# A change to a kernel

A Trainium2 kernel in raw Bass. Each change is traced through the code before it is run; then its result is given, and at the end why.

## The inputs

The reference program's inputs, by name, type and shape:

~~~text
L0_attn_x: float32 [8, 512, 128]
L0_attn_ln_g: float32 [128]
L0_attn_ln_b: float32 [128]
L0_attn_Wq: float32 [128, 128]
L0_attn_bq: float32 [128]
L0_attn_Wk: float32 [128, 128]
L0_attn_bk: float32 [128]
L0_attn_Wv: float32 [128, 128]
L0_attn_bv: float32 [128]
L0_attn_Wp: float32 [128, 128]
L0_attn_Wo: float32 [128, 128]
L0_attn_bo: float32 [128]
L0_attn_u_bias: float32 [16, 8]
L0_attn_v_bias: float32 [16, 8]
L0_ffn_rW: float32 [128, 8]
L0_ffn_rb: float32 [8]
L0_ffn_W1: float32 [8, 128, 512]
L0_ffn_b1: float32 [8, 512]
L0_ffn_W2: float32 [8, 512, 128]
L0_ffn_b2: float32 [8, 128]
L0_ffn_sW1: float32 [2, 128, 512]
L0_ffn_sb1: float32 [2, 512]
L0_ffn_sW2: float32 [2, 512, 128]
L0_ffn_sb2: float32 [2, 128]
L0_c: float32 [8, 128]
L0_wmod: float32 [128, 768]
L1_attn_Wq: float32 [128, 128]
L1_attn_Wk: float32 [128, 128]
L1_attn_Wv: float32 [128, 128]
L1_attn_Wo: float32 [128, 128]
L1_attn_lq1: float32 [8]
L1_attn_lk1: float32 [8]
L1_attn_lq2: float32 [8]
L1_attn_lk2: float32 [8]
L1_ffn_router_w: float32 [8, 128]
L1_ffn_router_b: float32 [8]
L1_ffn_w1: float32 [8, 128, 512]
L1_ffn_b1: float32 [8, 512]
L1_ffn_w2: float32 [8, 512, 128]
L1_ffn_b2: float32 [8, 128]
L1_ffn_gamma: float32 [128]
L1_ffn_beta: float32 [128]
L1_c: float32 [8, 128]
L1_wmod: float32 [128, 768]
~~~

## The kernel

This version passes the check below. Parts that the changes do not touch are left out, as marked.

~~~python
import math
from contextlib import ExitStack
import concourse.bass as bass
from concourse import mybir
F32 = mybir.dt.float32
BF16 = mybir.dt.bfloat16
ALU = mybir.AluOpType
ACT = mybir.ActivationFunctionType
AX_X = mybir.AxisListType.X
P = 128
B = 8
S = 512
D = 128
NB = S // P
HG = 4
GH = 4
DH = 8
NG = B * HG
PARTS = 6
KC = PARTS * DH
KM = 96
# ... lines 22 to 26 left out
HC = HID // P
NE = 8
NSH = 2
AW = S + 2
SCALE = DH ** -0.5
# ... lines 32 to 38 left out
def build(nc, a, out):
    with ExitStack() as ctx:
        def sb(name, shape, dt=F32, scope=ctx):
            return scope.enter_context(nc.sbuf_tensor(name, shape, dt))
        def sem(name):
            return ctx.enter_context(nc.semaphore(name))
# ... lines 45 to 63 left out
        identb = sb("identb", [P, P], BF16)
        masks = sb("masks", [P, 4 * P + 1], BF16)
        mask_t_low, mask_low, mask_up = masks[:, 0:P], masks[:, 2 * P:3 * P], masks[:, 3 * P:4 * P + 1]
# ... lines 67 to 103 left out
        out_bank = ctx.enter_context(nc.psum_tensor("outsum", [P, S], F32))
        bank = [pairs[i // 2][:, (i % 2) * S:(i % 2 + 1) * S] for i in range(6)] + [turn_bank, out_bank]
# ... lines 106 to 153 left out
        def setup_v(v):
# ... lines 155 to 220 left out
            src = wpt
            for i in range(3):
# ... lines 223 to 227 left out
                src = wp_rest
# ... lines 229 to 231 left out
        def setup_a(act):
            act.wait_ge(load_const, 16 * len(const_loads))
            nc.scalar.activation(silu_a[:, :], ct[:, :, :].rearrange("p l b -> p (l b)"), ACT.Exp,
                                 scale=-1.0).then_inc(setup_act, 1)
# ... lines 236 to 238 left out
        def setup_t(pe):
            pe.wait_ge(load_const, 16 * len(const_loads))
            pe.wait_ge(setup_dve, sat(S_DVE, "silu"))
            for layer in range(2):
                for m in range(6):
                    c0 = (layer * 6 + m) * B
                    mm = nc.tensor.matmul(bank[0][:, c0:c0 + B], wmod[:, layer, m * P:(m + 1) * P],
# ... lines 246 to 282 left out
        def load_q_stack(sp, dst, src, done):
            row = 0
            for part, copies in Q_RUNS:
                sp.dma_start(dst[row:row + copies * DH].rearrange("k h n -> k (h n)"),
                             src[part].unsqueeze(0).broadcast_to([copies, DH, GH * S])).then_inc(done, 16)
                row += copies * DH
        def load_k_stack(sp, dst, src, done):
            row = 0
            for run in K_RUNS:
                sp.dma_start(dst[row:row + run * DH].rearrange("k h n -> k (h n)"),
                             src[0:run].rearrange("i d n -> (i d) n")).then_inc(done, 16)
# ... lines 294 to 300 left out
            def at(self, value):
                return value + self.credit
# ... lines 303 to 306 left out
            def at(self, step, b):
                return self.credit * (b + 1) + self.steps.index(step) + 1
        class Layernorm:
# ... lines 310 to 314 left out
            def mean(self, src, pe_steps):
                nc.tensor.matmul(self.stat[:, :], mean_w[:, :], src[:, :], start=True, stop=True).then_inc(pe_steps.sem, 1)
# ... lines 317 to 327 left out
            def exp(self, act, tag, b, act_steps):
                act.wait_ge(act_steps.sem, act_steps.at(f"{tag}_log", b))
                nc.scalar.activation(self.rstd[:, :], self.log_var[:, :], ACT.Exp, scale=-0.5).then_inc(act_steps.sem, 1)
# ... lines 331 to 333 left out
            def center(self, v, tag, b, src, pe_steps, dve_steps):
                v.wait_ge(pe_steps.sem, pe_steps.at(f"{tag}_mean", b))
                nc.vector.tensor_tensor(self.centered[:, :], src[:, :], self.stat[:, :], ALU.subtract).then_inc(dve_steps.sem, 1)
            def norm(self, v, tag, b, act_steps, dve_steps):
                v.wait_ge(act_steps.sem, act_steps.at(f"{tag}_rstd", b))
                nc.vector.tensor_tensor(self.normed[:, :], self.centered[:, :], self.rstd[:, :], ALU.mult).then_inc(dve_steps.sem, 1)
            def affine(self, v, tag, b, dst, mul, add, dve_steps):
                v.wait_ge(dve_steps.sem, dve_steps.at(f"{tag}_norm", b))
                nc.vector.tensor_scalar(dst[:, :], self.normed[:, :], mul, add, ALU.mult, ALU.add).then_inc(dve_steps.sem, 1)
        ln0 = Layernorm("ln0_", bank[6])
        ln1 = Layernorm("ln1_", bank[7])
        def split_part(queue, eng, i, src, parts, remainder, steps, tag, b):
            if i:
                src = remainder
                queue.wait_ge(steps.sem, steps.at(f"{tag}_r{i}", b))
            eng.tensor_tensor(parts[i][:, :], src[:, :], ones_col[:, :].broadcast_to([P, S]), ALU.mult).then_inc(steps.sem, 1)
            if i < 2:
                queue.wait_ge(steps.sem, steps.at(f"{tag}_{i + 1}", b))
                eng.tensor_tensor(remainder[:, :], src[:, :], parts[i][:, :], ALU.subtract).then_inc(steps.sem, 1)
# ... lines 353 to 432 left out
        def proj_v(v):
# ... lines 434 to 444 left out
            def biases(b):
                v.wait_ge(p2_pe.sem, p2_pe.at("q", b))
                ve.tensor_scalar(qu[:, :], bank[0][:, :], qu_bias[:, :], SCALE, ALU.add, ALU.mult).then_inc(p2_dve.sem, 1)
                v.wait_ge(p2_pool.sem, p2_pool.at("qv_3", b - 1))
                ve.tensor_scalar(qv[:, :], bank[0][:, :], qv_bias[:, :], SCALE, ALU.add, ALU.mult).then_inc(p2_dve.sem, 1)
# ... lines 450 to 453 left out
                ve.tensor_tensor(edge_prod[:, 0:S - 1], qu[:, 0:S - 1], kt[:, 1:S], ALU.mult).then_inc(p2_dve.sem, 1)
# ... lines 455 to 495 left out
        def proj_pool(g):
            def split_weights(e, count):
# ... lines 498 to 501 left out
                for i, (hi_e, lo_e, whole_e) in enumerate((up_parts, down_parts)):
                    nc.gpsimd.tensor_tensor(hi_e, whole_e, ones, ALU.mult).then_inc(weight_parts.sem, 1)
# ... lines 504 to 515 left out
        def proj_a(act):
            def values(b):
                act.wait_ge(v_stored.sem, v_stored.at(32 * b))
                act.wait_ge(p2_pe.sem, p2_pe.at("v_t", b))
                nc.scalar.activation(vt[:, :], bank[2][:, :], ACT.Identity, bias=col["bv"]).then_inc(p2_act.sem, 1)
                act.wait_ge(p2_pe.sem, p2_pe.at("v_x", b))
                for t in range(NB):
                    last = nc.scalar.copy(vx[:, :, t, :, 0:DH],
                                          bank[3][:, t * P:(t + 1) * P].rearrange("p (g h d) -> p g h d", g=HG, h=GH))
                last.then_inc(p2_act.sem, 1)
            def edges(b):
                act.wait_ge(edge_stored.sem, edge_stored.at(16 * b))
                act.wait_ge(p2_pe.sem, p2_pe.at("edge", b))
                nc.scalar.copy(edge[:, 0:S - 1], bank[5][:, 0:S - 1]).then_inc(p2_act.sem, 1)
# ... lines 530 to 552 left out
        def proj_t(pe):
            def turn(b):
                pe.wait_ge(x_loaded.sem, x_loaded.at(16 * (b + 1)))
                pe.wait_ge(p0_dve.sem, p0_dve.at("x_t", b - 1))
                for t in range(NB):
                    mm = nc.tensor.transpose(bank[4][:, t * P:(t + 1) * P], x_tok[:, t, :], ident[:, :])
                mm.then_inc(p0_pe.sem, 1)
# ... lines 560 to 570 left out
            def project_v(b):
                pe.wait_ge(p2_act.sem, p2_act.at("v_x", b - 1))
                nc.tensor.matmul(bank[2][:, :], w0[:, 2 * P:3 * P], xn[:, :], start=True, stop=True).then_inc(p2_pe.sem, 1)
                for t in range(NB):
                    nc.tensor.matmul(bank[3][:, t * P:(t + 1) * P], xn[:, t * P:(t + 1) * P], w0[:, 3 * P:4 * P],
                                     start=True, stop=False)
                    mm = nc.tensor.matmul(bank[3][:, t * P:(t + 1) * P], ones_row[:, :], rows[:, 0:P],
                                          start=False, stop=True)
                mm.then_inc(p2_pe.sem, 1)
# ... lines 580 to 607 left out
        def layer0_heads():
# ... lines 609 to 613 left out
            RING = 21
# ... lines 615 to 637 left out
            def first(g):
# ... lines 639 to 687 left out
            def pair_free(pe, g, idx, rotates):
                at, group = idx - 3, g
                while True:
                    if at < 0:
                        at, group = at + RING, group - 1
# ... lines 693 to 696 left out
                if kind == "score":
                    pe.wait_ge(exp_done.sem, exp_done.at(UNITS0 * group + n + 1))
                else:
                    pe.wait_ge(rot_used.sem, rot_used.at(2 * (GH * (group + 1) + n) + 2))
            def pe_rotate(pe, n, r, par, h, pair):
                if h == 0:
                    pe.wait_ge(pos_loaded[par].sem, pos_loaded[par].at(2 * LOAD_DMAS * (r + 1)))
                for k in range(2):
                    mm = nc.tensor.matmul(pair[:, k * S:(k + 1) * S], wps[par][:, h, k * P:(k + 1) * P], qvs[par][:, h, :],
                                          start=True, stop=True)
                mm.then_inc(rot_ready.sem, 1)
            def turn_block(g, s, jb):
                ib, h = s // GH, s % GH
# ... lines 710 to 713 left out
            def pe_unit(pe, g, r, par, s, rotates):
                ib, h = s // GH, s % GH
                i0 = ib * P
# ... lines 717 to 750 left out
                nc.tensor.matmul(up_ap, lo_up, pe_hi[:, i0:S], start=False, stop=False, skip_group_check=True)
                nc.tensor.matmul(pair[:, S - P:S], identb[:, :], mask_low, start=False, stop=True, skip_group_check=True)
                n_up = P + 1 if ib < NB - 1 else P
                nc.tensor.matmul(pair[:, S:S + n_up], identb[:, :], mask_up[:, 0:n_up], start=False, stop=True,
                                 skip_group_check=True).then_inc(score_ready.sem, 1)
            def pe_turn(pe, g, s):
                pe.wait_ge(diag_added.sem, diag_added.at(UNITS0 * g + s + 1))
                turn_free(pe, g, s)
                for jb in range(NB):
                    mm = turn_block(g, s, jb)
                mm.then_inc(turned.sem, 1)
# ... lines 762 to 764 left out
            def pe_pv(pe, g, r, par, ib):
                pe.wait_ge(kept.sem, kept.at(UNITS0 * g + GH * (ib + 1)))
                if ib == 0:
                    pe.wait_ge(val_loaded[par].sem, val_loaded[par].at(16 * (r + 1)))
                    pe.wait_ge(out_copied.sem, out_copied.at(g))
                for jb in range(NB):
                    for h in range(GH):
                        mm = nc.tensor.matmul(out_bank[32 * h:32 * h + 32, ib * P:(ib + 1) * P], val[par][:, jb, h, :],
                                              prob_t[ib % 2][:, h, jb, :], start=(jb == 0), stop=(jb == NB - 1),
                                              skip_group_check=True)
                mm.then_inc(pv_done.sem, 1)
            def pe_group(pe, g, r, par, nxt):
                for s in range(UNITS0):
# ... lines 778 to 783 left out
                    if s == LAG and not first(g):
# ... lines 785 to 787 left out
            def pe_all(pe):
# ... lines 789 to 794 left out
                with pe.Fori(1, NG // 2 - 1) as r:
# ... lines 796 to 804 left out
            def dve_rotation(v, n, h, pair):
                for k, (dst, table) in enumerate(((rot_c, rot_cos), (rot_s, rot_sin))):
# ... lines 807 to 809 left out
                    nc.vector.tensor_tensor(dst[h % 2][:, :], pair[:, k * S:(k + 1) * S], table[:, :],
                                            ALU.mult).then_inc(rot_used.sem, 1)
            def dve_max(v, g, par, s):
                ib = s // GH
# ... lines 814 to 817 left out
                nc.vector.tensor_reduce(neg_max[par][:, s:s + 1], pair[:, S - (ib + 1) * P:2 * S - ib * P], AX_X,
                                        ALU.max, negate=True).then_inc(max_done.sem, 1)
            def dve_diag(v, g, s):
                i0 = (s // GH) * P
                v.wait_ge(exp_done.sem, exp_done.at(UNITS0 * g + s + 1))
                nc.vector.tensor_tensor(prob[s % 4][:, i0:i0 + P], prob[s % 4][:, i0:i0 + P],
                                        prob[s % 4][:, i0 + P:i0 + 2 * P], ALU.add).then_inc(diag_added.sem, 1)
# ... lines 825 to 828 left out
            def dve_out(v, g):
                v.wait_ge(pv_done.sem, pv_done.at(NB * (g + 1)))
                v.wait_ge(out_stored.sem, out_stored.at(16 * g))
                nc.vector.tensor_copy(out_sb[:, :], out_bank[:, :]).then_inc(out_copied.sem, 1)
            def dve_group(v, g, par, nxt):
                for t in range(UNITS0):
                    if t == NM_SLOT and not first(g):
# ... lines 836 to 841 left out
                    if t == LAG + 1 and not first(g):
# ... lines 843 to 846 left out
            def dve_all(v):
# ... lines 848 to 856 left out
                with v.Fori(1, NG // 2 - 1) as r:
# ... lines 858 to 879 left out
            def pool_group(g, group, nxt):
# ... lines 881 to 883 left out
            def pool_all(g):
# ... lines 885 to 893 left out
                with g.Fori(1, NG // 2 - 1) as r:
# ... lines 895 to 898 left out
            def act_exp(act, g, par, s):
                ib = s // GH
# ... lines 901 to 903 left out
                nc.scalar.activation(prob[s % 4][:, :], pair[:, S - (ib + 1) * P:2 * S - ib * P], ACT.Exp,
                                     bias=neg_max[par][:, s:s + 1]).then_inc(exp_done.sem, 1)
            def act_keep(act, g, s):
                ib, h = s // GH, s % GH
                act.wait_ge(turned.sem, turned.at(UNITS0 * g + s + 1))
                act.wait_ge(pv_done.sem, pv_done.at(NB * g + ib - 1))
                nc.scalar.copy(prob_t[ib % 2][:, h].rearrange("p b n -> p (b n)"), turn_bank[:, :]).then_inc(kept.sem, 1)
# ... lines 911 to 916 left out
            def act_all(act):
                act_group(act, 0, 0)
                act_group(act, 1, 1)
                with act.Fori(1, NG // 2) as r:
# ... lines 921 to 980 left out
        def three_stages(eng, stage1, stage2, both):
            stage1(0)
            both(0, 1, None)
            with eng.Fori(1, B - 1) as b:
# ... lines 985 to 987 left out
        def ffn_sp(sp):
            def loads(b):
# ... lines 990 to 993 left out
                for hg in range(HG):
                    sp.dma_start(negm[32 * hg:32 * hg + 32, :], groups(nm_d, b)[hg].unsqueeze(0).broadcast_to([DH, GH, S])
# ... lines 996 to 1035 left out
            def last(b):
# ... lines 1037 to 1040 left out
            three_stages(sp, stage1, last, both)
            for stored, dmas in ((x2_stored, 16), (v1_stored, 16), (q1_stored, stack_dmas), (k1_stored, stack_dmas)):
                sp.wait_ge(stored.sem, stored.at(dmas * B))
        def ffn_v(v):
            ve = nc.vector
            def merge(b):
                v.wait_ge(merge_loaded.sem, merge_loaded.at(merge_dmas * (b + 1)))
                ve.scalar_tensor_tensor(out=new_max[:, :], in0=negm[:, :], scalar=-1.0, in1=edge_in[:, :],
                                        op0=ALU.mult, op1=ALU.max).then_inc(f1_dve.sem, 1)
                v.wait_ge(f1_dve.sem, f1_dve.at("new_max", b))
                ve.scalar_tensor_tensor(out=arg[:, 0, :], in0=negm[:, :], scalar=-1.0, in1=new_max[:, :],
                                        op0=ALU.mult, op1=ALU.subtract).then_inc(f1_dve.sem, 1)
                ve.tensor_tensor(arg[:, 1, :], edge_in[:, :], new_max[:, :], ALU.subtract).then_inc(f1_dve.sem, 1)
            def merged(b):
                v.wait_ge(f1_act.sem, f1_act.at("w_b", b))
                ve.tensor_tensor(num[:, :], num[:, :], wgt[:, 0, :], ALU.mult).then_inc(f1_dve.sem, 1)
                ve.tensor_tensor(head[:, :], v_next[:, :], wgt[:, 1, :], ALU.mult).then_inc(f1_dve.sem, 1)
# ... lines 1058 to 1062 left out
                ve.tensor_tensor(head[:, :], num[:, :], new_max[:, :], ALU.mult).then_inc(f1_dve.sem, 1)
            def residual1(b):
                v.wait_ge(f1_pe.sem, f1_pe.at("attn", b))
                v.wait_ge(mod0_loaded.sem, mod0_loaded.at(16 * (b + 1)))
                ve.tensor_scalar(new_max[:, :], bank[6][:, :], col["bo"], modv[:, GA:GA + 1], ALU.add,
                                 ALU.mult).then_inc(f1_dve.sem, 1)
# ... lines 1069 to 1073 left out
            def router(b):
# ... lines 1075 to 1077 left out
                ve.tensor_reduce(top[:, :], logits[:, :, :], AX_X, ALU.max).then_inc(f1_dve.sem, 1)
                v.wait_ge(f1_dve.sem, f1_dve.at("top", b))
                ve.tensor_tensor(raw[:, :, :], logits[:, :, :], top[:, :].unsqueeze(2).broadcast_to([P, NB, NE]),
                                 ALU.subtract).then_inc(f1_dve.sem, 1)
                other = logits[:, :, :].unsqueeze(2).broadcast_to([P, NB, NE, NE])
                this = logits[:, :, :].unsqueeze(3).broadcast_to([P, NB, NE, NE])
# ... lines 1084 to 1088 left out
                ve.tensor_tensor(eq_v, eq_v, tie_low[:, :].unsqueeze(1).broadcast_to([P, NB, NE * NE]),
                                 ALU.mult).then_inc(f1_dve.sem, 1)
# ... lines 1091 to 1093 left out
                ve.tensor_reduce(rank[:, :, :], cmp_gt[:, :, :, :], AX_X, ALU.add).then_inc(f1_dve.sem, 1)
# ... lines 1095 to 1098 left out
                ve.tensor_tensor(w_tok[:, :, :], raw[:, :, :], rank[:, :, :], ALU.mult).then_inc(f1_dve.sem, 1)
                v.wait_ge(f1_dve.sem, f1_dve.at("raw", b))
                ve.tensor_reduce(raw_sum[:, :], w_tok[:, :, :], AX_X, ALU.add).then_inc(f1_dve.sem, 1)
# ... lines 1102 to 1104 left out
                ve.tensor_tensor(w_tok[:, :, :], w_tok[:, :, :], top[:, :].unsqueeze(2).broadcast_to([P, NB, NE]),
                                 ALU.mult).then_inc(f1_dve.sem, 1)
# ... lines 1107 to 1128 left out
            def shared(b):
# ... lines 1130 to 1132 left out
                ve.tensor_scalar(moe[:, :], bank[4][:, :], sh_bias[:, :], 1.0 / NSH, ALU.add, ALU.mult).then_inc(f2_dve.sem, 1)
            def weigh(b, i):
# ... lines 1135 to 1138 left out
                ve.tensor_tensor(term[i % 2][:, :], bank[4 + i % 2][:, :], w_all[:, EXPERTS[i], :],
                                 ALU.mult).then_inc(weighted.sem, 1)
            def residual2(b):
                v.wait_ge(summed.sem, summed.at(NE * (b + 1)))
                v.wait_ge(x2_stored.sem, x2_stored.at(16 * b))
                ve.scalar_tensor_tensor(out=x2[:, :], in0=moe[:, :], scalar=mod_kept[:, GB:GB + 1], in1=x1_kept[:, :],
                                        op0=ALU.mult, op1=ALU.add).then_inc(f2_dve.sem, 1)
# ... lines 1146 to 1206 left out
            def last(b):
# ... lines 1208 to 1216 left out
            three_stages(v, stage1, last, both)
        def ffn_pool(g):
            def den_merge(b):
                g.wait_ge(f1_act.sem, f1_act.at("w_b", b))
                nc.gpsimd.tensor_tensor(den[:, :], den[:, :], wgt[:, 0, :], ALU.mult).then_inc(f1_pool.sem, 1)
# ... lines 1222 to 1243 left out
        def ffn_a(act):
            def merge(b):
                for i, name in enumerate(("arg_a", "arg_b")):
                    act.wait_ge(f1_dve.sem, f1_dve.at(name, b))
                    nc.scalar.activation(wgt[:, i, :], arg[:, i, :], ACT.Exp).then_inc(f1_act.sem, 1)
            def router(b):
                act.wait_ge(f1_dve.sem, f1_dve.at("below", b))
                nc.scalar.activation(raw[:, :, :], raw[:, :, :], ACT.Exp).then_inc(f1_act.sem, 1)
# ... lines 1252 to 1259 left out
            def values(b):
                act.wait_ge(f3_pe.sem, f3_pe.at("v_x", b))
                act.wait_ge(v1_stored.sem, v1_stored.at(16 * b))
                for t in range(NB):
                    src = bank[7][:, t * P:(t + 1) * P].rearrange("p (g h d) -> p g h d", g=HG, h=2)
                    for x in range(2):
                        last_copy = nc.scalar.copy(vx1[:, :, t, x:GH:2, 0:2 * DH], src)
                last_copy.then_inc(f3_act.sem, 1)
# ... lines 1268 to 1272 left out
            def both(b, ahead, behind):
                for i in range(NX):
# ... lines 1275 to 1285 left out
                    if i == 6 and behind is not None:
                        values(behind)
                    if i == 8 and ahead is not None:
                        router(ahead)
            def last(b):
                ln1.square(act, "d", b, f3_dve, f3_act)
                ln1.root(act, "d", b, f3_pe, f3_act)
                values(b)
            act.wait_ge(f_init, 3)
            three_stages(act, stage1, last, both)
        def ffn_t(pe):
# ... lines 1297 to 1305 left out
            def down(b, i):
# ... lines 1307 to 1318 left out
                for c in range(HC):
# ... lines 1320 to 1324 left out
                    mm = nc.tensor.matmul(out_ap, w_hi, lo, start=False, stop=(c == HC - 1 and i != 0))
                mm.then_inc(down_done.sem, 1)
# ... lines 1327 to 1332 left out
            def router(b):
                pe.wait_ge(f1_dve.sem, f1_dve.at("c_mod", b))
                for t in range(NB):
                    nc.tensor.matmul(bank[6][:, t * NE:(t + 1) * NE], ht[:, t * P:(t + 1) * P], router_w[:, :],
                                     start=True, stop=False)
                    mm = nc.tensor.matmul(bank[6][:, t * NE:(t + 1) * NE], ones_row[:, :], rows[:, P:P + NE],
                                          start=False, stop=True)
                mm.then_inc(f1_pe.sem, 1)
            def turn_weights(b):
                pe.wait_ge(f1_dve.sem, f1_dve.at("w_tok", b))
                for t in range(NB):
                    mm = nc.tensor.transpose(bank[6][0:NE, t * P:(t + 1) * P], w_tok[:, t, :], ident[:, :])
                mm.then_inc(f1_pe.sem, 1)
# ... lines 1346 to 1355 left out
            def project_v(b):
                pe.wait_ge(f3_dve.sem, f3_dve.at("k", b))
                for t in range(NB):
                    mm = nc.tensor.matmul(bank[7][:, t * P:(t + 1) * P], h2[:, t * P:(t + 1) * P], w1w[:, 2 * P:3 * P],
                                          start=True, stop=True)
                mm.then_inc(f3_pe.sem, 1)
# ... lines 1362 to 1394 left out
                    turn_weights(ahead)
            def last(b):
                mean_d(b)
                ln1.var(pe, "d", b, f3_act, f3_pe)
                project_q(b)
                project_k(b)
                project_v(b)
            three_stages(pe, stage1, last, both)
        H1_BUFS = 4
        EXP_BANKS = 2
        MAX_BANKS = 4
        h1_scope = ExitStack()
        q_h1 = [sb(f"q_h1{i}", [P, GH, S], BF16, h1_scope) for i in range(H1_BUFS)]
        k_h1 = [sb(f"k_h1{i}", [P, GH, S], BF16, h1_scope) for i in range(H1_BUFS)]
        val_h1 = [sb(f"val_h1{i}", [P, NB, GH, 32], F32, h1_scope) for i in range(H1_BUFS)]
        prob_h1 = [sb(f"prob_h1{i}", [P, GH, S], F32, h1_scope) for i in range(2)]
        row_max1 = sb("row_max1", [P, GH, NB], F32, h1_scope)
        max_pad1 = sb("max_pad1", [P, NB, P], BF16, h1_scope)
        neg_max1 = sb("neg_max1", [KM + GH, S], BF16, h1_scope)
        out_sb1 = sb("out_sb1", [P, S], F32, h1_scope)
        h1_scope.close()
        h1_init = sem("h1_init")
        H1_INIT = 1 + H1_BUFS * (2 + GH)
        h1_loaded = [Count(f"h1_loaded{i}") for i in range(H1_BUFS)]
        h1_max_ready = Count("h1_max_ready")
        h1_max_used = Count("h1_max_used")
        h1_padded = Count("h1_padded")
        h1_turned = Count("h1_turned")
        h1_negated = Count("h1_negated")
        h1_neg_max = Count("h1_neg_max")
        h1_exp_ready = Count("h1_exp_ready")
        h1_exp_used = Count("h1_exp_used")
# ... lines 1427 to 1433 stand in the diff
            return g + 1, (k + 1) % H1_BUFS, r + (k + 1) // H1_BUFS
        def h1_sp(sp):
            def load(g, k):
                load_q_stack(sp, q_h1[k], one(qs1_d, g), h1_loaded[k].sem)
                load_k_stack(sp, k_h1[k], one(ks1_d, g), h1_loaded[k].sem)
                sp.dma_start(val_h1[k][:, :, :, :].rearrange("p t h d -> p (t h d)"), one(vx1_d, g)).then_inc(h1_loaded[k].sem, 16)
            def group(g, k, r):
                sp.wait_ge(h1_copied.sem, h1_copied.at(g + 1))
                sp.dma_start(one(o1_d, g), out_sb1[:, :]).then_inc(h1_stored.sem, 16)
                if not isinstance(g, int):
                    sp.wait_ge(h1_pv_done.sem, h1_pv_done.at(NB * (g + 1)))
                    load(g + H1_BUFS, k)
            sp.wait_ge(h1_init, H1_INIT)
            for k in range(H1_BUFS):
                load(k, k)
            with sp.Fori(0, NG // H1_BUFS - 1) as r:
                for k in range(H1_BUFS):
                    group(H1_BUFS * r + k, k, r)
            for k in range(H1_BUFS):
# ... lines 1453 to 1469 stand in the diff
                for ib in range(NB):
# ... lines 1471 to 1488 stand in the diff
                for h in range(GH):
                    mm = nc.tensor.matmul(out_bank[32 * h:32 * h + 32, j0:S], val_h1[k][:, jb, h, :],
                                          prob_h1[jb % 2][:, h, j0:S], start=(jb == 0), stop=(jb == NB - 1),
                                          skip_group_check=True)
                mm.then_inc(h1_pv_done.sem, 1)
# ... lines 1494 to 1514 stand in the diff
            with pe.Fori(1, NG // H1_BUFS - 1) as r:
                for k in range(H1_BUFS):
                    group(H1_BUFS * r + k, k, r)
            r = NG // H1_BUFS - 1
            for k in range(H1_BUFS):
                group(H1_BUFS * r + k, k, r)
# ... lines 1521 to 1556 stand in the diff
                ve.memset(q_h1[k][:, :, :], 0.0).then_inc(h1_init, 1)
                ve.memset(k_h1[k][:, :, :], 0.0).then_inc(h1_init, 1)
            v.wait_ge(h1_init, 1 + 2 * H1_BUFS)
            for k in range(H1_BUFS):
# ... lines 1561 to 1587 stand in the diff
        num2, den2 = [tsb(f"num2_{i}", [P, S]) for i in range(2)], [tsb(f"den2_{i}", [P, S]) for i in range(2)]
        rec2 = [tsb(f"rec2_{i}", [P, S]) for i in range(2)]
        diff, diff_normed, limited = tsb("diff", [P, S]), tsb("diff_normed", [P, S]), tsb("limited", [P, S])
        x3, x3_kept, x3_late, x4 = tsb("x3", [P, S]), tsb("x3_kept", [P, S]), tsb("x3_late", [P, S]), tsb("x4", [P, S])
        modt, modt_out = tsb("modt", [P, 6]), tsb("modt_out", [P, 6])
        h3 = tsb("h3", [P, S])
        act_hid = tsb("act_hid", [P, HC, S])
        ffn_out, final = tsb("ffn_out", [P, S]), tsb("final", [P, S])
        out_tok = tsb("out_tok", [P, NB, D])
        ln2 = Layernorm("ln2_", bank[4], tail_scope)
        tail_scope.close()
        den_loaded, num_loaded = Count("den_loaded"), Count("num_loaded")
        x1_loaded, modt_loaded, modt_out_loaded = Count("x1_loaded"), Count("modt_loaded"), Count("modt_out_loaded")
        out_done = Count("out_done")
        t0_dve = Steps("t0_dve", "r_0", "r_1", "n_0", "n_1", "diff")
        t1_dve = Steps("t1_dve", "o_limit", "o_norm")
        t1_act = Steps("t1_act", "o_square", "o_log", "o_rstd")
        t1_pe = Steps("t1_pe", "o_var")
        t2_dve = Steps("t2_dve", "x3", "e_center", "e_norm", "e_mod")
        t2_act = Steps("t2_act", "e_square", "e_log", "e_rstd")
        t2_pe = Steps("t2_pe", "attn", "e_mean", "e_var")
        t3_dve = Steps("t3_dve", "keep_x3", "y", "f_center")
        t4_dve = Steps("t4_dve", "f_norm", "f_mod", "x4")
        hand_dve = Steps("hand_dve", "x3")
        t3_act = Steps("t3_act", "relu0", "relu1", "relu2", "relu3", "f_square")
        t4_act, t4_pe = Steps("t4_act", "f_log", "f_rstd"), Steps("t4_pe", "f_var")
        t5_act, t5_pe = Steps("t5_act", "out"), Steps("t5_pe", "out")
        t3_pe = Steps("t3_pe", "up0", "up1", "up2", "up3", "down", "f_mean")
        out_v = out.rearrange("b (t p) d -> b p t d", p=P)
        TAIL_STAGES = 6
        def tail_sp(sp):
            def load_sums(b):
                sp.wait_ge(t0_dve.sem, t0_dve.at("diff", b - 1))
# ... lines 1621 to 1636 left out
            def body(merge_of, norm_of, _, expert_of, final_of, out_of):
# ... lines 1638 to 1647 left out
            with sp.Fori(TAIL_STAGES - 1, B) as t:
# ... lines 1649 to 1652 left out
        def tail_v(v):
# ... lines 1654 to 1657 left out
            def merge(b):
                v.wait_ge(num_loaded.sem, num_loaded.at(32 * (b + 1)))
                v.wait_ge(t0_dve.sem, t0_dve.at("r_0", b))
                ve.scalar_tensor_tensor(out=num2[0][:, :], in0=num2[0][:, :], scalar=lam_cols[:, 0:1],
                                        in1=rec2[0][:, :], op0=ALU.mult, op1=ALU.mult).then_inc(t0_dve.sem, 1)
                v.wait_ge(t0_dve.sem, t0_dve.at("r_1", b))
                ve.tensor_tensor(num2[1][:, :], num2[1][:, :], rec2[1][:, :], ALU.mult).then_inc(t0_dve.sem, 1)
                v.wait_ge(t0_dve.sem, t0_dve.at("n_1", b))
                v.wait_ge(t1_dve.sem, t1_dve.at("o_norm", b - 1))
                ve.scalar_tensor_tensor(out=diff[:, :], in0=num2[1][:, :], scalar=lam_cols[:, 1:2], in1=num2[0][:, :],
                                        op0=ALU.mult, op1=ALU.add).then_inc(t0_dve.sem, 1)
            def diff_norm(b):
                v.wait_ge(t1_act.sem, t1_act.at("o_rstd", b))
                ve.scalar_tensor_tensor(out=limited[:, :], in0=bank[4][:, :], scalar=lam_cols[:, 2:3],
                                        in1=ln2.rstd[:, :], op0=ALU.is_lt, op1=ALU.mult).then_inc(t1_dve.sem, 1)
                v.wait_ge(t1_dve.sem, t1_dve.at("o_limit", b))
                v.wait_ge(t2_pe.sem, t2_pe.at("attn", b - 1))
                ve.scalar_tensor_tensor(out=diff_normed[:, :], in0=diff[:, :], scalar=1.0 - LAMBDA_INIT,
                                        in1=limited[:, :], op0=ALU.mult, op1=ALU.mult).then_inc(t1_dve.sem, 1)
            def residual3(b):
# ... lines 1678 to 1681 left out
                ve.scalar_tensor_tensor(out=x3[:, :], in0=bank[6][:, :], scalar=modt[:, GA:GA + 1], in1=xt[:, :],
                                        op0=ALU.mult, op1=ALU.add).then_inc(t2_dve.sem, 1)
# ... lines 1684 to 1698 left out
            def residual4(b):
# ... lines 1700 to 1703 left out
                ve.scalar_tensor_tensor(out=x4[:, :], in0=final[:, :], scalar=modt_out[:, GB:GB + 1],
                                        in1=x3_late[:, :], op0=ALU.mult, op1=ALU.add).then_inc(t4_dve.sem, 1)
# ... lines 1706 to 1709 left out
            def body(merge_of, norm_of, project_of, expert_of, final_of, _):
# ... lines 1711 to 1736 left out
            with v.Fori(TAIL_STAGES - 1, B) as t:
# ... lines 1738 to 1740 left out
        def tail_a(act):
# ... lines 1742 to 1745 left out
            def output(b):
                act.wait_ge(t5_pe.sem, t5_pe.at("out", b))
                act.wait_ge(out_done.sem, out_done.at(16 * b))
                nc.scalar.copy(out_tok[:, :, :].rearrange("p t d -> p (t d)"), bank[5][:, :]).then_inc(t5_act.sem, 1)
            def body(_, norm_of, project_of, expert_of, final_of, out_of):
# ... lines 1751 to 1779 left out
            with act.Fori(TAIL_STAGES - 1, B) as t:
# ... lines 1781 to 1783 left out
        def tail_t(pe):
# ... lines 1785 to 1797 left out
            def down(b):
                pe.wait_ge(t4_act.sem, t4_act.at("f_log", b - 1))
                for c in range(HC):
                    pe.wait_ge(t3_act.sem, t3_act.at(f"relu{c}", b))
                    mm = nc.tensor.matmul(bank[7][:, :], down1_w[:, c, :], act_hid[:, c, :], start=(c == 0),
                                          stop=(c == HC - 1))
                mm.then_inc(t3_pe.sem, 1)
            def turn(b):
                pe.wait_ge(t4_dve.sem, t4_dve.at("x4", b))
                pe.wait_ge(t5_act.sem, t5_act.at("out", b - 1))
                for t in range(NB):
                    mm = nc.tensor.transpose(bank[5][:, t * P:(t + 1) * P], x4[:, t * P:(t + 1) * P], ident[:, :])
                mm.then_inc(t5_pe.sem, 1)
            def body(_, norm_of, project_of, expert_of, final_of, out_of):
# ... lines 1812 to 1835 left out
            with pe.Fori(TAIL_STAGES - 1, B) as t:
# ... lines 1837 to 1839 left out
        h0 = layer0_heads()
        @block.sync
        def _(sp):
# ... lines 1843 to 1846 left out
            h0[0](sp)
# ... lines 1848 to 1854 left out
        def _(pe):
# ... lines 1856 to 1859 left out
            h0[1](pe)
# ... lines 1861 to 1867 left out
        def _(v):
# ... lines 1869 to 1872 left out
            h0[2](v)
# ... lines 1874 to 1880 left out
        def _(g):
# ... lines 1882 to 1885 left out
            h0[3](g)
# ... lines 1887 to 1891 left out
        def _(act):
# ... lines 1893 to 1896 left out
            h0[4](act)
# ... lines 1898 to 1900 left out
            h1_a(act)
            barrier(act, 4)
            tail_a(act)
def shape_constants():
# ... lines 1905 to 1920 left out
    group, head = i // 32, i % GH
    e = np.arange(NE)
    return {
        "c_ident": np.eye(P, dtype=f32), "c_masks": masks.astype(f32),
        "c_mean": np.full((P, P), 1.0 / D, f32),
        "c_headones": ((group[:, None] == group) & (head[:, None] == head)).astype(f32),
# ... lines 1927 to 1974 left out
~~~

## The check

Each version is built for the chip and then run in the instruction-level simulator with its race detector on. The run must end, and the outputs must be finite and agree with the reference within bounds. A version can fail by a data race, a semaphore race, a deadlock, NaN or inf, wrong values, a read of memory that it has not written, or a refusal by the build. The simulator fills memory that was never written with NaN and refuses most reads of bytes that still belong to an earlier tile.

## Change 1, to the kernel above

~~~diff
--- before.py
+++ after.py
@@ -1427,7 +1427,10 @@
         h1_pv_done = Count("h1_pv_done")
         h1_copied = Count("h1_copied")
         h1_stored = Count("h1_stored")
-        UNITS = NB * GH
+        MAX_ITEMS = [(0, 0, 4), (1, 0, 2), (1, 2, 2)] + [(ib, h, 1) for ib in (2, 3) for h in range(GH)]
+        EXP_ITEMS = [(jb, h, 1) for jb in (0, 1) for h in range(GH)] + [(2, 0, 2), (2, 2, 2), (3, 0, 4)]
+        NM, NU = len(MAX_ITEMS), len(EXP_ITEMS)
+        UP_TO = [1 + max(u for u, item in enumerate(EXP_ITEMS) if item[0] == jb) for jb in range(NB)]
         def following(g, k, r):
             if isinstance(g, int) and g + 1 >= NG:
                 return None
@@ -1453,17 +1456,19 @@
                 group(NG - H1_BUFS + k, k, NG // H1_BUFS - 1)
             sp.wait_ge(h1_stored.sem, h1_stored.at(16 * NG))
         def h1_t(pe):
-            def max_unit(n, k, r, m):
-                h, ib = m // NB, m % NB
-                dst = bank[EXP_BANKS + m % MAX_BANKS]
+            def max_item(n, k, r, m):
+                ib, h0, heads = MAX_ITEMS[m]
+                i0, w = ib * P, (ib + 1) * P
+                dst = bank[EXP_BANKS + (NM * k + m) % MAX_BANKS][:, 0:heads * w].rearrange("p (h n) -> p h n", h=heads)
                 if m == 0:
                     pe.wait_ge(h1_loaded[k].sem, h1_loaded[k].at((2 * LOAD_DMAS + 16) * (r + 1)))
-                pe.wait_ge(h1_max_used.sem, h1_max_used.at(UNITS * n + m - MAX_BANKS + 1))
-                i0, w = ib * P, (ib + 1) * P
-                nc.tensor.matmul(dst[:, 0:w], q_h1[k][0:KM, h, i0:w], k_h1[k][0:KM, h, 0:w], start=True, stop=False,
-                                 skip_group_check=True)
-                nc.tensor.matmul(dst[:, i0:w], identb[:, :], mask_low, start=False, stop=True,
-                                 skip_group_check=True).then_inc(h1_max_ready.sem, 1)
+                pe.wait_ge(h1_max_used.sem, h1_max_used.at(NM * n + m - MAX_BANKS + 1))
+                nc.tensor.matmul(dst[:, :, i0:w], identb[:, :], mask_low.unsqueeze(1).broadcast_to([P, heads, P]),
+                                 start=True, stop=False, skip_group_check=True)
+                for x in range(heads):
+                    mm = nc.tensor.matmul(dst[:, x, :], q_h1[k][0:KM, h0 + x, i0:w], k_h1[k][0:KM, h0 + x, 0:w],
+                                          start=False, stop=(x == heads - 1), skip_group_check=True)
+                mm.then_inc(h1_max_ready.sem, 1)
             def turn_maxima(n):
                 pe.wait_ge(h1_padded.sem, h1_padded.at(n + 1))
                 pe.wait_ge(h1_negated.sem, h1_negated.at(n))
@@ -1471,18 +1476,22 @@
                     mm = nc.tensor.matmul(bank[6][:, ib * P:(ib + 1) * P], max_pad1[:, ib, :], identb[:, :],
                                           start=True, stop=True)
                 mm.then_inc(h1_turned.sem, 1)
-            def exp_unit(g, k, u):
-                jb, h = u // GH, u % GH
-                dst, j0 = bank[u % EXP_BANKS], (u // GH) * P
+            def exp_item(g, k, u):
+                jb, h0, heads = EXP_ITEMS[u]
+                j0 = jb * P
+                w = S - j0
+                dst = bank[(NU * k + u) % EXP_BANKS][:, 0:heads * w].rearrange("p (h n) -> p h n", h=heads)
                 if u == 0:
                     pe.wait_ge(h1_neg_max.sem, h1_neg_max.at(g + 1))
-                pe.wait_ge(h1_exp_used.sem, h1_exp_used.at(UNITS * g + u - EXP_BANKS + 1))
-                nc.tensor.matmul(dst[:, j0:S], k_h1[k][:, h, j0:j0 + P], q_h1[k][:, h, j0:S], start=True, stop=False,
-                                 skip_group_check=True)
-                nc.tensor.matmul(dst[:, j0:j0 + P], identb[:, :], mask_t_low, start=False, stop=True,
-                                 skip_group_check=True).then_inc(h1_exp_ready.sem, 1)
+                pe.wait_ge(h1_exp_used.sem, h1_exp_used.at(NU * g + u - EXP_BANKS + 1))
+                nc.tensor.matmul(dst[:, :, 0:P], identb[:, :], mask_t_low.unsqueeze(1).broadcast_to([P, heads, P]),
+                                 start=True, stop=False, skip_group_check=True)
+                for x in range(heads):
+                    mm = nc.tensor.matmul(dst[:, x, :], k_h1[k][:, h0 + x, j0:j0 + P], q_h1[k][:, h0 + x, j0:S],
+                                          start=False, stop=(x == heads - 1), skip_group_check=True)
+                mm.then_inc(h1_exp_ready.sem, 1)
             def values(g, k, jb):
-                pe.wait_ge(h1_exp_used.sem, h1_exp_used.at(UNITS * g + GH * (jb + 1)))
+                pe.wait_ge(h1_exp_used.sem, h1_exp_used.at(NU * g + UP_TO[jb]))
                 if jb == 0:
                     pe.wait_ge(h1_copied.sem, h1_copied.at(g))
                 j0 = jb * P
@@ -1494,21 +1503,22 @@
             def group(g, k, r, first=False):
                 ahead = following(g, k, r)
                 m = 0
-                for s in range(UNITS):
+                for s in range(NU):
                     if ahead is not None:
-                        for _ in range(min(2 - s % 2, UNITS - m)):
-                            max_unit(*ahead, m)
+                        for _ in range(min(2 if s < 4 else 1, NM - m)):
+                            max_item(*ahead, m)
                             m += 1
-                    exp_unit(g, k, s)
+                    exp_item(g, k, s)
                     if s == 1 and not first:
                         values(g - 1, (k - 1) % H1_BUFS, NB - 1)
-                    if s % GH == 1 and s > GH:
-                        values(g, k, s // GH - 1)
-                    if s == 11 and ahead is not None:
+                    for jb in range(NB - 1):
+                        if s == UP_TO[jb] + (1 if jb < 2 else 0):
+                            values(g, k, jb)
+                    if s == 9 and ahead is not None:
                         turn_maxima(ahead[0])
             pe.wait_ge(h1_init, H1_INIT)
-            for m in range(UNITS):
-                max_unit(0, 0, 0, m)
+            for m in range(NM):
+                max_item(0, 0, 0, m)
             turn_maxima(0)
             for k in range(H1_BUFS):
                 group(k, k, 0, first=(k == 0))
@@ -1521,36 +1531,24 @@
             values(NG - 1, H1_BUFS - 1, NB - 1)
         def h1_v(v):
             ve = nc.vector
-            def row_maxima(n, h):
-                for ib in range(NB):
-                    m = h * NB + ib
-                    v.wait_ge(h1_max_ready.sem, h1_max_ready.at(UNITS * n + m + 1))
-                    ve.tensor_reduce(row_max1[:, h, ib:ib + 1], bank[EXP_BANKS + m % MAX_BANKS][:, 0:(ib + 1) * P], AX_X,
-                                     ALU.max).then_inc(h1_max_used.sem, 1)
+            def row_maxima(n, k):
+                for m, (ib, h0, heads) in enumerate(MAX_ITEMS):
+                    w = (ib + 1) * P
+                    v.wait_ge(h1_max_ready.sem, h1_max_ready.at(NM * n + m + 1))
+                    src = bank[EXP_BANKS + (NM * k + m) % MAX_BANKS][:, 0:heads * w].rearrange("p (h n) -> p h n", h=heads)
+                    ve.tensor_reduce(row_max1[:, h0:h0 + heads, ib], src, AX_X, ALU.max, negate=True
+                                     ).then_inc(h1_max_used.sem, 1)
             def negatives(n, k):
-                v.wait_ge(h1_max_used.sem, h1_max_used.at(UNITS * (n + 1)))
+                v.wait_ge(h1_max_used.sem, h1_max_used.at(NM * (n + 1)))
                 ve.tensor_copy(max_pad1[:, :, KM:KM + GH].rearrange("p t h -> p h t"), row_max1[:, :, :]).then_inc(h1_padded.sem, 1)
-                v.wait_ge(h1_turned.sem, h1_turned.at(n + 1))
-                v.wait_ge(h1_neg_max.sem, h1_neg_max.at(n))
-                ve.tensor_scalar(neg_max1[KM:KM + GH, :], bank[6][KM:KM + GH, :], -1.0, None,
-                                 ALU.mult).then_inc(h1_negated.sem, 1)
                 v.wait_ge(h1_negated.sem, h1_negated.at(n + 1))
-                v.wait_ge(h1_exp_ready.sem, h1_exp_ready.at(UNITS * (n - 1) + 1))
+                v.wait_ge(h1_exp_ready.sem, h1_exp_ready.at(NU * (n - 1) + 1))
                 ve.tensor_copy(q_h1[k][KM:KM + GH, :, :], neg_max1[KM:KM + GH, :].unsqueeze(1).broadcast_to([GH, GH, S])
                                ).then_inc(h1_neg_max.sem, 1)
-            def sums(g):
-                v.wait_ge(h1_pv_done.sem, h1_pv_done.at(NB * (g + 1)))
-                v.wait_ge(h1_stored.sem, h1_stored.at(16 * g))
-                ve.tensor_copy(out_sb1[:, :], out_bank[:, :]).then_inc(h1_copied.sem, 1)
-            def group(g, k, r, first=False):
+            def group(g, k, r):
                 ahead = following(g, k, r)
                 if ahead is not None:
-                    row_maxima(ahead[0], 0)
-                if not first:
-                    sums(g - 1)
-                if ahead is not None:
-                    for h in range(1, GH):
-                        row_maxima(ahead[0], h)
+                    row_maxima(ahead[0], ahead[1])
                     negatives(ahead[0], ahead[1])
             ve.memset(max_pad1[:, :, :], 0.0).then_inc(h1_init, 1)
             for k in range(H1_BUFS):
@@ -1561,27 +1559,50 @@
                 for h in range(GH):
                     ve.tensor_copy(k_h1[k][KM:KM + GH, h, :],
                                    identb[KM:KM + GH, KM + h:KM + h + 1].broadcast_to([GH, S])).then_inc(h1_init, 1)
-            for h in range(GH):
-                row_maxima(0, h)
+            row_maxima(0, 0)
             negatives(0, 0)
             for k in range(H1_BUFS):
-                group(k, k, 0, first=(k == 0))
+                group(k, k, 0)
             with v.Fori(1, NG // H1_BUFS - 1) as r:
                 for k in range(H1_BUFS):
                     group(H1_BUFS * r + k, k, r)
             r = NG // H1_BUFS - 1
             for k in range(H1_BUFS):
                 group(H1_BUFS * r + k, k, r)
+        def h1_a(act):
+            def exp_item(g, k, u):
+                jb, h0, heads = EXP_ITEMS[u]
+                w = S - jb * P
+                if h0 == 0:
+                    act.wait_ge(h1_pv_done.sem, h1_pv_done.at(NB * g + jb - 1))
+                act.wait_ge(h1_exp_ready.sem, h1_exp_ready.at(NU * g + u + 1))
+                nc.scalar.activation(prob_h1[jb % 2][:, h0:h0 + heads, jb * P:S],
+                                     bank[(NU * k + u) % EXP_BANKS][:, 0:heads * w].rearrange("p (h n) -> p h n", h=heads),
+                                     ACT.Exp, scale=SCALE).then_inc(h1_exp_used.sem, 1)
+            def sums(g):
+                act.wait_ge(h1_pv_done.sem, h1_pv_done.at(NB * (g + 1)))
+                act.wait_ge(h1_stored.sem, h1_stored.at(16 * g))
+                nc.scalar.copy(out_sb1[:, :], out_bank[:, :]).then_inc(h1_copied.sem, 1)
+            def negated(n):
+                act.wait_ge(h1_turned.sem, h1_turned.at(n + 1))
+                act.wait_ge(h1_neg_max.sem, h1_neg_max.at(n))
+                nc.scalar.copy(neg_max1[KM:KM + GH, :], bank[6][KM:KM + GH, :]).then_inc(h1_negated.sem, 1)
+            def group(g, k, first=False, last=False):
+                for u in range(NU):
+                    exp_item(g, k, u)
+                    if u == 2 and not first:
+                        sums(g - 1)
+                    if u == NU - 2 and not last:
+                        negated(g + 1)
+            negated(0)
+            for k in range(H1_BUFS):
+                group(k, k, first=(k == 0))
+            with act.Fori(1, NG // H1_BUFS - 1) as r:
+                for k in range(H1_BUFS):
+                    group(H1_BUFS * r + k, k)
+            for k in range(H1_BUFS):
+                group(NG - H1_BUFS + k, k, last=(k == H1_BUFS - 1))
             sums(NG - 1)
-        def h1_a(act):
-            with act.Fori(0, NG) as g:
-                for u in range(UNITS):
-                    jb, h = u // GH, u % GH
-                    if h == 0:
-                        act.wait_ge(h1_pv_done.sem, h1_pv_done.at(NB * g + jb - 1))
-                    act.wait_ge(h1_exp_ready.sem, h1_exp_ready.at(UNITS * g + u + 1))
-                    nc.scalar.activation(prob_h1[jb % 2][:, h, jb * P:S], bank[u % EXP_BANKS][:, jb * P:S], ACT.Exp,
-                                         scale=SCALE).then_inc(h1_exp_used.sem, 1)
         tail_scope = ExitStack()
         def tsb(name, shape, dt=F32):
             return sb(name, shape, dt, tail_scope)
~~~

### Trace

1. The diff in order, without judgement.
 - Constants: `UNITS` goes; `MAX_ITEMS`, `EXP_ITEMS`, `NM`, `NU`, `UP_TO` arrive.
 - `max_item`: several heads per bank in banks 2..5, mask matmul first; semaphores `h1_max_used`, `h1_max_ready`, `h1_loaded`.
 - `exp_item`: the same for banks 0 and 1, with `h1_exp_used`, `h1_exp_ready`, `h1_neg_max`; `values` takes a new wait count.
 - PE `group`: new interleaving.
 - `h1_v`: reduces over `[P, heads, w]` with `negate=True`; negation and output copy removed.
 - `h1_a`: gains `sums` (bank 7 to `out_sb1`) and `negated` (bank 6 to `neg_max1`), with an unrolled-by-four loop.

2. Constants. `MAX_ITEMS` has 3 + 8 = 11 entries and `EXP_ITEMS` 8 + 2 + 1 = 11. The last indices by jb are 3, 7, 9, 10, so `UP_TO` = [4, 8, 10, 11]. Coverage of max items: ib 0 has four heads, ib 1 has 2+2, ib 2 and 3 have one each. Exp coverage is complete likewise. Widths `heads * w`: 4·128, 2·256, 384, 512 for maxima; 512, 384, 2·256, 4·128 for exp. None exceeds 512 fp32, one bank.

3. Bank rotation. Could the bank chosen from k disagree with the count from n? With n = 4r + k, 11n + m = 44r + 11k + m; 44r is 0 mod 4 and mod 2. So `(NM * k + m) % MAX_BANKS` equals the running index mod 4, and the exp bank the index mod 2. For k=3, m=10 the residue is 43 mod 4 = 3, and the next group's k=0, m=0 gives 0, consecutive. The wait `NM * n + m - MAX_BANKS + 1` asks that item index-4 be reduced; `NU * g + u - EXP_BANKS + 1` asks for index-2. Both match the reuse distance.

4. Accumulation. The mask matmul has `start=True` on `dst[:, :, i0:w]`, then each head has `start=False` over `dst[:, x, :]`. For ib=1, heads=2, the mask sets columns 128..255 and 384..511; columns 0..127 and 256..383 remain clear. Does a mixed matmul give wrong sums? The Trainium skill's PSUM page says a `first_mm` clears bits over the whole bank on the written quadrants, and later matmuls add where the bit is set and overwrite where clear, element by element along columns. All 128 partitions are written each time, so the quadrant granularity is harmless. Only one start is issued per bank use, so no head clears another's. Result: score plus mask on the diagonal block, score elsewhere.

5. Operands. The moving operand is a bf16 mask with a zero step, `[P, heads, P]`, at most 512 columns, against an output of the same shape; partitions still come from dim 0. `identb` is bf16 `[P, P]`. The reduction takes `[P, heads, w]` to `row_max1[:, h0:h0 + heads, ib]`, shape `[P, heads]`, the form of `tensor_reduce(top[:, :], logits[:, :, :], AX_X, ...)`. One PSUM input on VectorE is legal. ScalarE reads `[P, heads, w]` and writes the same shape of `prob_h1`. In `negated`, four partitions from 96 are read from bank 6 and written to bf16 SBUF, which ScalarE can do.

6. Negation. `row_max1` now holds -max, padded to bf16, transposed by `max_pad1`, copied by ACT, then broadcast into `q_h1[k][KM:KM + GH]`. Formerly +max was rounded and then multiplied by -1. Rounding is symmetric in sign, so values agree. One negation was removed and one added.

7. PE order with max items: s=0..3 issue two each (8), s=4,5,6 one each (11 total). `values` runs for jb=0 at s=5, jb=1 at s=9, jb=2 at s=10, jb=3 at the next group's s=1. `turn_maxima` is at s=9. Its `h1_padded` wait needs all 11 reductions, whose matmuls are already issued by s=6. Its `h1_negated.at(n)` was produced by ACT in the previous group.

8. Deadlock on ACT, group g. u=0 waits `h1_pv_done` 4g-1, u=4 waits 4g, u=8 waits 4g+1, u=10 waits 4g+2. The value 4g comes from `values(g-1, ..., 3)` at PE s=1, whose own wait is exp count 11g. `sums(g-1)` after u=2 also waits 4g. PE reaches s=1 needing only exp counts up to 11g, so it proceeds. `values(g, 0)` at s=5 needs `h1_copied` g, given by that `sums`, and exp count 11g+4. PE's exp item 5 needs count 11g+4, from u=3, which follows `sums`. No cycle.

9. ACT after u=9 waits `h1_turned` g+2. PE at s=9 has issued exp item 9, then `values(g, 1)` with count 11g+8, already met, then the turn. PE s=10 needs count 11g+10, already made by u=9. Then u=10 needs 4g+2, given by `values(g, 1)`. It closes. DVE's `negatives` waits `h1_negated` n+1 from this ACT copy and `h1_exp_ready` 11(n-1)+1, the first exp item of group n-1, long issued.

10. First and last trips. ACT begins with `negated(0)`: `h1_turned` 1 comes from PE's prologue, fed by `row_maxima(0, 0)` and the pad copy. PE's first exp waits `h1_neg_max` 1. At the end `following` returns None for integer g = NG-1 on PE and DVE, and ACT passes `last` for k=3; `negated` is thus called 32 times against 32 turns. `sums(NG - 1)` now closes `h1_a`, matching PE's trailing `values(NG - 1, ...)`. Negative static waits go no lower than before (-10 against -15, -3 unchanged). The credit lines are left out.

11. Removed DVE waits. Does `max_pad1` lose its protection against PE's transposing read? DVE now waits `h1_negated` n+1, which ACT raises after `h1_turned` n+1, so the next pad copy follows the read. `row_max1` rewrites follow the same chain through `h1_padded`. `neg_max1` is rewritten only after `h1_neg_max.at(n)`; bank 6 only after `h1_negated.at(n)`.

12. `prob_h1` and outputs. Buffer jb%2 at jb=2 waits for `values(g, 0)`; jb=3 for `values(g, 1)`; jb=0 for `values(g-1, 2)`; jb=1 for `values(g-1, 3)`. The `h0 == 0` item is first of each jb. `values` waits on `UP_TO`, so every head is written. `out_bank` is overwritten only after `h1_copied.at(g)`, and `out_sb1` after `h1_stored`. SP's reload of `q_h1[k]` waits 4(g+1), after all PE reads of that buffer, since matmuls complete in order. In this phase each moved semaphore still has one incrementing engine.

13. At the phase end SP waits `h1_stored` 16·NG, which implies the last ACT copy finished before the tail may overwrite bank 7. The entry barrier lines are left out; ACT's first write follows `h1_turned` anyway.

14. Weighing: no fault was found. The riskiest new access is the mixed overwrite-and-add of `dst[:, x, :]` after a partial mask start, closed by the per-column written bits after `start=True`. Residual risk lies in the builder's acceptance of the three-dimensional broadcast matmul. The forecast is a pass.

Verdict before the run: it passes the check (chance of passing: 85 in 100).

### Result

The version passed the check. It also gave the right result on a Trainium2 chip.

## Why change 1 passed

A near version produced NaN or inf:

~~~text
NonfiniteError: dt.float32@pair0_set:[[1024, 128], [1, 512]]_acted has 9 nonfinite elements, 0.01373291015625%
~~~

From that version to this one:

~~~diff
--- before.py
+++ after.py
@@ -1464,9 +1464,10 @@
                     pe.wait_ge(h1_loaded[k].sem, h1_loaded[k].at((2 * LOAD_DMAS + 16) * (r + 1)))
                 pe.wait_ge(h1_max_used.sem, h1_max_used.at(NM * n + m - MAX_BANKS + 1))
+                nc.tensor.matmul(dst[:, :, i0:w], identb[:, :], mask_low.unsqueeze(1).broadcast_to([P, heads, P]),
+                                 start=True, stop=False, skip_group_check=True)
                 for x in range(heads):
-                    nc.tensor.matmul(dst[:, x, :], q_h1[k][0:KM, h0 + x, i0:w], k_h1[k][0:KM, h0 + x, 0:w],
-                                     start=True, stop=False, skip_group_check=True)
-                nc.tensor.matmul(dst[:, :, i0:w], identb[:, :], mask_low.unsqueeze(1).broadcast_to([P, heads, P]),
-                                 start=False, stop=True, skip_group_check=True).then_inc(h1_max_ready.sem, 1)
+                    mm = nc.tensor.matmul(dst[:, x, :], q_h1[k][0:KM, h0 + x, i0:w], k_h1[k][0:KM, h0 + x, 0:w],
+                                          start=False, stop=(x == heads - 1), skip_group_check=True)
+                mm.then_inc(h1_max_ready.sem, 1)
             def turn_maxima(n):
                 pe.wait_ge(h1_padded.sem, h1_padded.at(n + 1))
@@ -1484,9 +1485,10 @@
                     pe.wait_ge(h1_neg_max.sem, h1_neg_max.at(g + 1))
                 pe.wait_ge(h1_exp_used.sem, h1_exp_used.at(NU * g + u - EXP_BANKS + 1))
+                nc.tensor.matmul(dst[:, :, 0:P], identb[:, :], mask_t_low.unsqueeze(1).broadcast_to([P, heads, P]),
+                                 start=True, stop=False, skip_group_check=True)
                 for x in range(heads):
-                    nc.tensor.matmul(dst[:, x, :], k_h1[k][:, h0 + x, j0:j0 + P], q_h1[k][:, h0 + x, j0:S],
-                                     start=True, stop=False, skip_group_check=True)
-                nc.tensor.matmul(dst[:, :, 0:P], identb[:, :], mask_t_low.unsqueeze(1).broadcast_to([P, heads, P]),
-                                 start=False, stop=True, skip_group_check=True).then_inc(h1_exp_ready.sem, 1)
+                    mm = nc.tensor.matmul(dst[:, x, :], k_h1[k][:, h0 + x, j0:j0 + P], q_h1[k][:, h0 + x, j0:S],
+                                          start=False, stop=(x == heads - 1), skip_group_check=True)
+                mm.then_inc(h1_exp_ready.sem, 1)
             def values(g, k, jb):
                 pe.wait_ge(h1_exp_used.sem, h1_exp_used.at(NU * g + UP_TO[jb]))
~~~

The place most likely to break is the packing of several heads into one bank. The Trainium skill's PSUM page gives the rule: `first_mm` clears written bits over the whole 2 KiB bank, and a later matmul adds where the bit is set and overwrites where it is clear.

Here only the mask matmul has `start=True`. Each head then runs with `start=False`, adding onto the mask columns and overwriting the others. No head clears another's bits, since no second start occurs in that bank use.

The near version gave every head `start=True` and put the mask last. The last head's start cleared the earlier heads' bits, so the mask overwrote their diagonal scores. For `(0, 0, 4)` the first three heads keep mask values only, so their row maxima ignore the scores.

The `EXP_ITEMS` with jb = 0 hold one head each, so their scores stay intact and are offset by a maximum that can be far too small. Exp can then overflow. The message reports 9 nonfinite elements, 9 of 128 × 512, in a tensor named for `pair0` and `acted`. That is likely the Exp read of bank 0; the message does not name the instruction.

The trace in hindsight. The forecast was right. Step 4 decided it: it worked the ib = 1 item by columns and noted a single start per bank use, the very point the near version broke. The recount agrees: 11 and 11 items, `UP_TO` of 4, 8, 10, 11, turns at s = 9, and 32 calls of `negated`. The pass settles step 14's doubt over the broadcast matmul operand. Steps 10 and 13 leave the credit and entry barrier lines open, as they are left out; step 13 relied on `h1_turned` instead.

To carry over. When several matmul groups are packed into one PSUM bank on the same quadrants and a later matmul must add to all of them, check that no matmul after the first in that bank use has `start=True`, and follow the written bits column by column.
